# A change to a kernel

A Trainium2 kernel in raw Bass. Each change is traced through the code before it is run; then its result is given, and at the end why.

## The inputs

From the reference program:

~~~python
kernel_name = 'mk_vit_tower_d1_tok_img768_r4_f3a22c'
~~~

The reference program's inputs, by name, type and shape:

~~~text
x: float32 [8, 3, 96, 96]
L0_tok_w: float32 [192, 3, 8, 8]
L0_tok_b: float32 [192]
L0_attn_W_in: float32 [192, 902]
L0_attn_conv_w: float32 [512, 4]
L0_attn_conv_b: float32 [512]
L0_attn_dt_bias: float32 [6]
L0_attn_A_log: float32 [6]
L0_attn_D: float32 [6]
L0_attn_norm_w: float32 [384]
L0_attn_W_out: float32 [384, 192]
L0_ffn_ln1_w: float32 [192]
L0_ffn_ln1_b: float32 [192]
L0_ffn_ln2_w: float32 [192]
L0_ffn_ln2_b: float32 [192]
L0_ffn_attn_qkv_w: float32 [192, 576]
L0_ffn_attn_qkv_b: float32 [576]
L0_ffn_attn_proj_w: float32 [192, 192]
L0_ffn_attn_proj_b: float32 [192]
L0_ffn_w_g: float32 [192, 8]
L0_ffn_exp_fc_w: float32 [8, 192, 768]
L0_ffn_exp_fc_b: float32 [8, 1, 768]
L0_ffn_exp_proj_w: float32 [8, 768, 192]
L0_ffn_exp_proj_b: float32 [8, 1, 192]
~~~

## The kernel

This version passes the check below. Parts that the changes do not touch are left out, as marked.

~~~python
from contextlib import ExitStack
import concourse.bass as bass
from concourse import mybir
ALU = mybir.AluOpType
ACT = mybir.ActivationFunctionType
F32 = mybir.dt.float32
BF16 = mybir.dt.bfloat16
I32 = mybir.dt.int32
AX = mybir.AxisListType
IMAGES = 8
CHANNELS, SIDE, PATCH = 3, 96, 8
GRID = SIDE // PATCH
TOKENS = GRID * GRID
T = TOKENS // 2
TILES = 2 * IMAGES
D = 192
HALF = D // 2
NTOK = IMAGES * TOKENS
D_INNER = 2 * D
HEADS, HEAD = 6, 64
STATE = 64
NCH = (D_INNER + 2 * STATE) // 128
TAPS = 4
D_PROJ = 2 * D_INNER + 2 * STATE + HEADS
AHEADS, AHEAD = 12, 16
PAD = 32
GROUPS = AHEADS // 4
EXPERTS = 8
CAP = 360
CHUNK = CAP // 3
FF = 4 * D
FT = FF // 128
ROW = D + EXPERTS + 1
GATE0, TOKCOL = D, D + EXPERTS
SLOTS = EXPERTS * CAP
OUT_OF_RANGE = 8192.0
EPS = 1e-5
QMAX = 127.0
MAGIC = 12582912.0
assert CAP == int(2 * 1.25 * NTOK // EXPERTS) and CAP % 2 == 0 and NTOK == TILES * T
def tower(nc, a, out):
    with ExitStack() as ctx:
        def sb(name, shape, dt=F32):
            return ctx.enter_context(nc.sbuf_tensor(name, shape, dt))
        def over(arena, at, shape, dt=F32):
            names = "abcdef"[:len(shape) - 1]
            size = 1
            for n in shape[1:]:
                size *= n
            end = at + (size if dt == F32 else size // 2)
            view = arena[0:shape[0], at:end]
            if dt != F32:
                view = view.bitcast(dt)
            return view.rearrange(f"p ({' '.join(names)}) -> p {' '.join(names)}", **dict(zip(names, shape[1:]))), end
        def sem(name):
            return ctx.enter_context(nc.semaphore(name))
        xslots = nc.dram_tensor("xslots", [SLOTS, ROW], F32, kind="Internal").ap()
        ysum = nc.dram_tensor("ysum", [NTOK + CAP, D], F32, kind="Internal").ap()
        ps = ctx.enter_context(nc.psum_tensor("ps", [128, 8, 512], F32))
# ... lines 60 to 62 left out
        probs, n = over(arena_p, 0, [T, GROUPS, 4, 3, T])
        probsT, _ = over(arena_p, n, [T, GROUPS, 4, 3, T])
# ... lines 65 to 77 left out
        xd, _ = over(arena_q, 0, [T, TILES, ROW])
        ident = sb("ident", [128, 128])
        identb = sb("identb", [128, 128], BF16)
        r_le_t = sb("r_le_t", [T, T], BF16)
        r_gt_s = sb("r_gt_s", [T, T], BF16)
        r_lt_t = sb("r_lt_t", [T, T], BF16)
        onesb = sb("onesb", [T, T], BF16)
        onecol = sb("onecol", [128, 1])
        sumrow = sb("sumrow", [128, 128])
        causal = sb("causal", [T, 3, T])
        maskneg = sb("maskneg", [T, 3, T], BF16)
        minus_half = sb("minus_half", [T, TILES])
        revw = sb("revw", [T, TILES, EXPERTS])
        restart = sb("restart", [T, EXPERTS * 2 * TILES])
        win = sb("win", [HALF, 2, D_PROJ])
# ... lines 93 to 106 left out
        vb = sb("vb", [T, D])
# ... lines 108 to 153 left out
        yg = sb("yg", [128, 3, TOKENS])
        ysq = sb("ysq", [128, 3, TOKENS])
        msq = sb("msq", [T, 2])
        rms = sb("rms", [T, 2])
        xh = sb("xh", [T, 2, 2, D])
        xT = sb("xT", [HALF, 2, TOKENS])
        qs = sb("qs", [128, GROUPS, TOKENS])
        ks = sb("ks", [128, GROUPS, TOKENS])
        vaug = sb("vaug", [T, 2, AHEADS, PAD])
        smax = sb("smax", [T, 3, 4, 2])
        rden = sb("rden", [128, GROUPS, TOKENS])
        pvs = yg
        att = ysq
        x1 = sb("x1", [T, 2, D])
        xh2 = sb("xh2", [T, 2, D])
        x2 = sb("x2", [T, 2, D])
        x2T = sb("x2T", [HALF, 2, TOKENS])
        base = sb("base", [T, 2, D])
        lg = sb("lg", [T, TILES, EXPERTS])
        top = sb("top", [T, 2, TILES])
# ... lines 174 to 180 left out
        before = sb("before", [T, EXPERTS, 2 * TILES])
# ... lines 182 to 193 left out
        fill = sb("fill", [CHUNK, 3, ROW])
# ... lines 195 to 261 left out
        s_xT = sem("s_xT")
        s_q1 = sem("s_q1")
        s_k1 = sem("s_k1")
        s_q2 = sem("s_q2")
        s_k2 = sem("s_k2")
        s_v = sem("s_v")
        s_vaug = sem("s_vaug")
        s_s = sem("s_s")
        s_sub = sem("s_sub")
        s_exp = sem("s_exp")
        s_pT = sem("s_pT")
        s_pTe = sem("s_pTe")
        s_pv = sem("s_pv")
        s_ao = sem("s_ao")
        s_pvs = sem("s_pvs")
        s_sel = sem("s_sel")
        s_pr = sem("s_pr")
        s_x1 = sem("s_x1")
        s_base = sem("s_base")
        s_based = sem("s_based")
        s_var2 = sem("s_var2")
        s_rstd2 = sem("s_rstd2")
# ... lines 284 to 287 left out
        s_lgp = sem("s_lgp")
        s_lg = sem("s_lg")
        s_ln_step = sem("s_ln_step")
        s_max_step = sem("s_max_step")
        s_x1_step = sem("s_x1_step")
        s_ao_step = sem("s_ao_step")
        s_hot = sem("s_hot")
        s_pre = sem("s_pre")
        s_slot = sem("s_slot")
        s_pd = sem("s_pd")
        s_pe = sem("s_pe")
        s_gate = sem("s_gate")
        s_r_step = sem("s_r_step")
# ... lines 301 to 317 left out
        s_ex = [sem("s_ex0"), sem("s_ex1")]
        def bc(ap, n):
            return ap.unsqueeze(len(ap.shape)).to_broadcast(list(ap.shape) + [n])
        def bc_at(ap, at, n):
            v = ap.unsqueeze(at)
            s = list(v.shape)
            s[at] = n
            return v.to_broadcast(s)
        def imgs(t, i):
            return t[:, bass.ds(i * 2, 2), :]
        def tile(t, i, j):
            return t[:, bass.ds(i * 2 + j, 1), :].rearrange("t o d -> t (o d)")
        def run_slots(eng, slot):
            slot(0, 0, True, False)
            with eng.Fori(1, IMAGES - 2, 2) as i:
                slot(i, 1, False, False)
                slot(i + 1, 0, False, False)
            slot(7, 1, False, True)
        class Chain:
            def __init__(self, eng, s, i, per):
                self.eng, self.s, self.i, self.per, self.n = eng, s, i, per, 0
            def __call__(self, ins):
                self.n += 1
                ins.then_inc(self.s, 1)
                self.eng.wait_ge(self.s, self.i * self.per + self.n)
            def close(self):
                assert self.n == self.per, (self.n, self.per)
        block = ctx.enter_context(nc.Block())
        NPAR, NPART = 6, 14
        @block.sync
        def _(sp):
            def load(dst, src, s):
                sp.dma_start(dst, src).then_inc(s, 16)
# ... lines 351 to 372 left out
            def load_weights(e, p):
                load(fcw[:, p, :, :], a["L0_ffn_exp_fc_w"][e].rearrange("(c p) f -> p c f", p=HALF), s_ew[p])
                load(pjw[:, p, :, :], a["L0_ffn_exp_proj_w"][e].rearrange("(f p) d -> p f d", p=128), s_ew[p])
# ... lines 376 to 386 left out
            def load_rows(e, p):
                load(xs[:, p, :, :], xslots[bass.ds(e * CAP, CAP), :].rearrange("(c p) n -> p c n", p=CHUNK), s_ex[p])
# ... lines 389 to 404 left out
        def _(act):
            def load(dst, src, s):
                act.dma_start(dst, src).then_inc(s, 16)
            act_f = nc.scalar.activation
            for c in range(2):
                load(xin[:, c, NTOK // 2:], a["patches"][c * HALF:(c + 1) * HALF, NTOK // 2:], s_x)
            load(win_tok[:], a["patch_w"].rearrange("(c p) d -> p c d", p=HALF), s_w)
            for dst, name in ((tokb, "L0_tok_b"), (dtb, "L0_attn_dt_bias"), (alog, "L0_attn_A_log"),
                              (ln2w, "L0_ffn_ln2_w"), (ln2b, "L0_ffn_ln2_b"), (projb, "L0_ffn_attn_proj_b")):
                load(dst[:], a[name].rearrange("(o d) -> o d", o=1).to_broadcast(list(dst.shape)), s_w)
            act.wait_ge(s_w, 16 * 7)
            act_f(aexp[:], alog[:], ACT.Exp).then_inc(s_aexp, 1)
            act.wait_ge(s_rnd, 1)
            act_f(wqT[:].rearrange("p c k -> p (c k)"), rndw[:], ACT.Copy, bias=-MAGIC)
            act_f(xqT[:].rearrange("p c t -> p (c t)"), rnd, ACT.Copy, bias=-MAGIC).then_inc(s_q, 1)
            for b in range(IMAGES):
                act.wait_ge(s_hnT, b + 1)
                act_f(hnT[:, :, b * TOKENS:(b + 1) * TOKENS],
                      ps[0:HALF, b % 2, 0:2 * TOKENS].rearrange("k (c t) -> k c t", c=2), ACT.Copy).then_inc(s_hnTe, 1)
            act.wait_ge(s_dtT, 1)
            act_f(dtT[:].rearrange("h (n t) -> h n t", n=3), ps[0:HEADS, 2:5, 0:NTOK // 3], ACT.Copy).then_inc(s_dtTe, 1)
            act.wait_ge(s_dabs, 1)
            act_f(dexp[:], dabs[:], ACT.Exp, scale=-1.0).then_inc(s_dexp, 1)
            act.wait_ge(s_donep, 1)
            act_f(dlog[:], donep[:], ACT.Ln).then_inc(s_dlog, 1)
            def square(m):
                act.wait_ge(s_yg, m + 1)
                act_f(ysq[:], yg[:], ACT.Square).then_inc(s_ysq, 1)
            def ssm_slot(i, p, first, last):
                act.wait_ge(s_proj, i * 3 + 2)
                act.wait_ge(s_conv, i)
                act_f(xpad[:, 0:3, TAPS - 1:], ps[:, 1, 0:3 * TOKENS].rearrange("k (c t) -> k c t", c=3), ACT.Copy)
                act_f(xpad[:, 3, TAPS - 1:], ps[:, 2, 0:TOKENS], ACT.Copy).then_inc(s_xpad, 1)
                act.wait_ge(s_seg, i + 1)
                act.wait_ge(s_mix, i)
                act_f(decay[:].rearrange("s k h t -> s k (h t)"), ps[0:T, 5:8, 0:HEADS * T], ACT.Exp).then_inc(s_decay, 1)
                if not first:
                    square(i - 1)
                act.wait_ge(s_proj, i * 3 + 3)
                act_f(sz[:, p, :, :].rearrange("k c t -> k (c t)"), ps[:, 0, 0:3 * TOKENS], ACT.Silu).then_inc(s_z, 1)
                act.wait_ge(s_conv, i + 1)
                act_f(xc[:, p, :, :], conv[:], ACT.Silu).then_inc(s_xc, 1)
            run_slots(act, ssm_slot)
            square(IMAGES - 1)
            act.wait_ge(s_part, 16 * NPART)
            def enter_T(m):
                act.wait_ge(s_xhT, m + 1)
                for c in range(2):
                    ins = act_f(xT[:, c, :], ps[0:HALF, 4, c * TOKENS:(c + 1) * TOKENS], ACT.Identity,
                                bias=ln1b[:, c:c + 1], scale=ln1w[:, c:c + 1])
                ins.then_inc(s_xT, 1)
            def weighted(m):
                act.wait_ge(s_pv, m + 1)
                act_f(pvs[:].rearrange("p c t -> p (c t)"), ps[:, 7, 0:GROUPS * TOKENS], ACT.Copy).then_inc(s_pvs, 1)
            def att_x2(m):
                act.wait_ge(s_x2T, m + 1)
                act_f(x2T[:], ps[0:HALF, 4, 0:2 * TOKENS].rearrange("k (c t) -> k c t", c=2), ACT.Copy).then_inc(s_x2Te, 1)
            def logits(m):
                act.wait_ge(s_lgp, m + 1)
                act_f(imgs(lg, m), ps[0:T, 4, 0:2 * EXPERTS].rearrange("t (j e) -> t j e", j=2), ACT.Copy).then_inc(s_lg, 1)
            def att_slot(i, p, first, last):
                if not first:
                    weighted(i - 1)
                act.wait_ge(s_q1, i + 1)
                for c in range(GROUPS):
                    ins = act_f(qs[:, c, :], ps[:, 5, c * TOKENS:(c + 1) * TOKENS], ACT.Identity, bias=qkb[:, 0, c:c + 1])
                ins.then_inc(s_q2, 1)
                for r in range(3):
                    act.wait_ge(s_sub, i * 3 + (r + 1))
                    act_f(probs[:, r], probs[:, r], ACT.Exp).then_inc(s_exp, 1)
                    act.wait_ge(s_pT, i * 3 + (r + 1))
                    act_f(probsT[:, r].rearrange("s (b g) k t -> s b (g k t)", b=2),
                          ps[0:T, 5:7, 0:6 * T], ACT.Copy).then_inc(s_pTe, 1)
                    if r == 1 and not last:
                        enter_T(i + 1)
                if not first:
                    att_x2(i - 1)
                    logits(i - 1)
            enter_T(0)
            run_slots(act, att_slot)
            weighted(IMAGES - 1)
            att_x2(IMAGES - 1)
            logits(IMAGES - 1)
            act.wait_ge(s_pd, 1)
            act_f(pexp[:], pdiff[:], ACT.Exp).then_inc(s_pe, 1)
            def exp_slot(e, p, first, last):
                for f in range(FT):
                    if f == 0:
                        act.wait_ge(s_pj, e)
                    act.wait_ge(s_fc, e * FT + (f + 1))
                    act_f(hid[:, f, :], ps[:, 2 + (2 * p + f) % 4, 0:CAP], ACT.Gelu,
                          bias=fcb[:, bass.ds(e * FT + f, 1)]).then_inc(s_gelu, 1)
            run_slots(act, exp_slot)
        @block.gpsimd
        def _(pool):
# ... lines 500 to 507 left out
            g.memset(restart[:], 1.0)
            g.memset(fill[:], 0.0)
            g.memset(onesb[:], 1.0)
            g.memset(onecol[:], 1.0)
            g.memset(minus_half[:], -0.5)
            g.memset(xpad[:, :, 0:TAPS - 1], 0.0)
            g.memset(vaug[:], 1.0)
            g.memset(wqk[:], 0.0)
            g.memset(projw[:], 0.0)
            g.memset(sumrow[:], 0.0)
            g.memset(qkb[:], 0.0).then_inc(s_padb, 1)
            pool.wait_ge(s_padb, 1)
            for m in (ident, identb):
                g.affine_select(out=m[:], in_=m[:], compare_op=ALU.not_equal, fill=1.0, base=0,
                                pattern=[[-1, 128]], channel_multiplier=1)
            g.affine_select(out=sumrow[:], in_=sumrow[:], compare_op=ALU.not_equal, fill=1.0, base=-AHEAD,
                            pattern=[[-PAD, 4], [0, PAD]], channel_multiplier=1)
            g.affine_select(out=r_le_t[:], in_=r_le_t[:], compare_op=ALU.is_ge, fill=0.0, base=0,
                            pattern=[[1, T]], channel_multiplier=-1)
            g.affine_select(out=r_gt_s[:], in_=r_gt_s[:], compare_op=ALU.is_gt, fill=0.0, base=0,
                            pattern=[[-1, T]], channel_multiplier=1)
            g.affine_select(out=r_lt_t[:], in_=r_lt_t[:], compare_op=ALU.is_gt, fill=0.0, base=0,
                            pattern=[[1, T]], channel_multiplier=-1)
            g.affine_select(out=causal[:, 0:3:2, :], in_=causal[:, 0:3:2, :], compare_op=ALU.is_ge, fill=0.0,
                            base=0, pattern=[[0, 2], [1, T]], channel_multiplier=-1)
            g.affine_select(out=maskneg[:, 0:3:2, :], in_=maskneg[:, 0:3:2, :], compare_op=ALU.is_ge, fill=-1e30,
# ... lines 534 to 553 left out
            for k in range(2):
                for c in range(2):
                    src = wqkv[:, c, k * D:(k + 1) * D].rearrange("p (h d) -> p h d", d=AHEAD)
                    g.tensor_scalar(wqk[:, c, k, :, 0:AHEAD], src, 1.0 if k else scale, None, ALU.mult)
            g.tensor_scalar(qkb[:, 0, :], qkb[:, 0, :], scale, None, ALU.mult).then_inc(s_prep, 1)
            def pow_rms(m):
                pool.wait_ge(s_msq, m + 1)
                g.tensor_tensor(rms[:], msq[:], minus_half[:, 0:2], ALU.pow).then_inc(s_rms, 1)
            pool.wait_ge(s_as, 1)
            def ssm_slot(i, p, first, last):
                pool.wait_ge(s_seg, i)
                for k in range(3):
                    ins = g.tensor_tensor(amask[:, k], bc_at(bc_at(r_le_t[:], 1, HEADS), 1, 2),
                                          bc(asplit[:, k, bass.ds(i * 2, 2), :], T), ALU.mult)
                ins.then_inc(s_amask, 1)
                if not first:
                    pow_rms(i - 1)
            run_slots(pool, ssm_slot)
            pow_rms(IMAGES - 1)
            def rstd_ln(i):
                for n in range(2):
                    pool.wait_ge(s_var1, i * 2 + (n + 1))
                    g.tensor_tensor(rstd[:], veps[:], minus_half[:, 0:2], ALU.pow).then_inc(s_rstd1, 1)
            def after_attention(m):
                pool.wait_ge(s_x1, m + 1)
                pool.wait_ge(s_based, (m + 1) * 16)
                g.tensor_tensor(base[:], x1[:], imgs(h, m), ALU.add).then_inc(s_base, 1)
                pool.wait_ge(s_var2, m + 1)
                g.tensor_tensor(rstd[:], veps[:], minus_half[:, 0:2], ALU.pow).then_inc(s_rstd2, 1)
                pool.wait_ge(s_x2, m + 1)
                g.tensor_copy(xd[:, bass.ds(m * 2, 2), 0:D], x2[:]).then_inc(s_xd, 1)
            rstd_ln(0)
            g.iota(xd[:, :, TOKCOL].bitcast(I32), pattern=[[T, TILES]], base=0, channel_multiplier=1).then_inc(s_tokcol, 1)
            def att_slot(i, p, first, last):
                if not last:
                    rstd_ln(i + 1)
                if not first:
                    after_attention(i - 1)
            run_slots(pool, att_slot)
            after_attention(IMAGES - 1)
            pool.wait_ge(s_gate, 1)
            pool.wait_ge(s_slot, 1)
            pool.wait_ge(s_xd, IMAGES)
            pool.wait_ge(s_tokcol, 1)
# ... lines 598 to 603 left out
            pool.wait_ge(s_based, 16 * (IMAGES + 1))
            def exp_slot(e, p, first, last):
                pool.wait_ge(s_relay, e)
                pool.wait_ge(s_og, e + 1)
                pool.wait_ge(s_add, e * 48)
                g.tensor_tensor(sparep[:], onecol[0:1, :], onecol[0:1, :], ALU.mult).then_inc(s_relay, 1)
                for c in range(3):
                    g.indirect_dma_start(out=ysum[:, :],
                                         out_offset=bass.IndirectOffsetOnAxis(
                                             ap=xs[:, p, c, TOKCOL:TOKCOL + 1].bitcast(I32), axis=0),
                                         in_=og[:, p, c, :], in_offset=None, compute_op=ALU.add).then_inc(s_add, 16)
            run_slots(pool, exp_slot)
        @block.vector
        def _(dve):
            v = nc.vector
            dve.wait_ge(s_x, 16 * 4)
            v.tensor_reduce(absmax[0:HALF, 0:1], xin.rearrange("x c t -> x (c t)"), AX.X, ALU.max,
                            apply_absolute_value=True).then_inc(s_absmax, 1)
            dve.wait_ge(s_w, 16 * 7)
            v.tensor_reduce(absmax[0:HALF, 1:2], win_tok[:].rearrange("p j k -> p (j k)"), AX.X, ALU.max,
                            apply_absolute_value=True).then_inc(s_absmax, 1)
            dve.wait_ge(s_absall, 1)
            link = Chain(dve, s_a0, 0, 99)
# ... lines 627 to 653 left out
            for j in range(TILES):
                v.tensor_scalar(hn[:, j, :], h[:, j, :], mv_all[:, j, 0:1], rstd_all[:, j:j + 1],
                                ALU.subtract, ALU.mult).then_inc(s_hn, 1)
            dve.wait_ge(s_dtp, 1)
            link(v.tensor_tensor(dpre[:], ps[0:T, 5, 0:TILES * HEADS].rearrange("t (j h) -> t j h", h=HEADS),
# ... lines 659 to 680 left out
            def gate_y(m, q):
                step = Chain(dve, s_y_step, m, 1)
                dve.wait_ge(s_y, m + 1)
                for c in range(3):
                    ins = v.scalar_tensor_tensor(out=yg[:, c, :], in0=xc[:, q, c, :], scalar=dskip[:, c:c + 1],
                                                 in1=ps[:, 3, c * TOKENS:(c + 1) * TOKENS], op0=ALU.mult, op1=ALU.add)
                step(ins)
                v.tensor_tensor(yg[:], yg[:], sz[:, q], ALU.mult).then_inc(s_yg, 1)
            def residual(m):
                dve.wait_ge(s_wo, m + 1)
                v.tensor_scalar(msq[:], ps[0:T, 4, 400:402], 1.0 / D_INNER, EPS, ALU.mult, ALU.add).then_inc(s_msq, 1)
                dve.wait_ge(s_rms, m + 1)
                for j in range(2):
                    ins = v.scalar_tensor_tensor(out=tile(h, m, j), in0=ps[0:T, 4, j * D:(j + 1) * D],
                                                 scalar=rms[:, j:j + 1], in1=tile(h, m, j), op0=ALU.mult, op1=ALU.add)
                ins.then_inc(s_h1, 1)
            def ssm_slot(i, p, first, last):
                step = Chain(dve, s_conv_step, i, TAPS - 1)
                dve.wait_ge(s_xpad, i + 1)
# ... lines 700 to 725 left out
                dve.wait_ge(s_decay, i + 1)
                v.tensor_tensor(mix[:, p], decay[:], bc_at(cbm[:], 2, HEADS), ALU.mult).then_inc(s_mix, 1)
            run_slots(dve, ssm_slot)
            gate_y(IMAGES - 1, 1)
            residual(IMAGES - 1)
            def spread(step, src, s_var_):
                v.memset(spare[:], 0.0)
                v.bn_stats(stats[:, 0, :], src(0))
                step(v.bn_stats(stats[:, 1, :], src(1)))
                v.memset(spare[:], 0.0)
                v.bn_aggr(mv[:, 0, :], stats[:, 0, :])
                step(v.bn_aggr(mv[:, 1, :], stats[:, 1, :]))
                v.tensor_scalar_add(veps[:], mv[:, :, 1], EPS).then_inc(s_var_, 1)
            def normalise(src, dst, s_rstd_, count):
                dve.wait_ge(s_rstd_, count)
                for j in range(2):
                    ins = v.tensor_scalar(dst(j), src(j), mv[:, j, 0:1], rstd[:, j:j + 1], ALU.subtract, ALU.mult)
                return ins
            def enter(i, p):
                step = Chain(dve, s_ln_step, i, 5)
                spread(step, lambda j: tile(h, i, j), s_var1)
                step(normalise(lambda j: tile(h, i, j), lambda j: tile(u, i, j), s_rstd1, i * 2 + 1))
                spread(step, lambda j: tile(u, i, j), s_var1)
                normalise(lambda j: tile(u, i, j), lambda j: xh[:, p, j, :], s_rstd1, i * 2 + 2).then_inc(s_xh, 1)
                step.close()
            def softmax_shift(step, i, r):
                dve.wait_ge(s_s, i * 3 + (r + 1))
                if r < 2:
                    sc = ps[0:T, 2 * r:2 * r + 2, 0:6 * T].rearrange("t b (c s) -> t b c s", c=2)
                    own, both = sc[:, :, :, 0:T], sc[:, :, :, T:3 * T]
                    top4 = smax[:, r].rearrange("t (b c) j -> t b c j", b=2)
                    to = probs[:, r].rearrange("t (b c) k s -> t b c (k s)", b=2)
                else:
                    own, both, top4 = ps[0:T, 0:4, 0:T], ps[0:T, 0:4, T:3 * T], smax[:, r]
                    to = probs[:, r].rearrange("t g k s -> t g (k s)")
                v.tensor_reduce(top4[..., 0], own, AX.X, ALU.max)
                step(v.tensor_reduce(top4[..., 1], both, AX.X, ALU.max))
                v.tensor_tensor(to[..., 0:T], own, bc(top4[..., 0], T), ALU.subtract)
                v.tensor_tensor(to[..., T:3 * T], both, bc(top4[..., 1], 2 * T), ALU.subtract).then_inc(s_sub, 1)
            def attended(m):
                step = Chain(dve, s_ao_step, m, 1)
                dve.wait_ge(s_sel, m + 1)
                step(v.reciprocal(rden[:].rearrange("p c t -> p (c t)"), ps[:, 4, 0:GROUPS * TOKENS]))
                v.tensor_tensor(att[:], pvs[:], rden[:], ALU.mult).then_inc(s_ao, 1)
            def after_attention(m, between=None):
                step = Chain(dve, s_x1_step, m, 5)
                dve.wait_ge(s_pr, m + 1)
                step(v.tensor_tensor(x1[:], ps[0:T, 4, 0:2 * D].rearrange("t (j d) -> t j d", j=2),
                                     bc_at(projb[:], 1, 2), ALU.add))
                v.tensor_tensor(x1[:], x1[:], imgs(u, m), ALU.add).then_inc(s_x1, 1)
                dve.wait_ge(s_x1, m + 1)
                spread(step, lambda j: x1[:, j, :], s_var2)
                if between:
                    between()
                step(normalise(lambda j: x1[:, j, :], lambda j: xh2[:, j, :], s_rstd2, m + 1))
                step(v.tensor_tensor(xh2[:], xh2[:], bc_at(ln2w[:], 1, 2), ALU.mult))
                v.tensor_tensor(x2[:], xh2[:], bc_at(ln2b[:], 1, 2), ALU.add).then_inc(s_x2, 1)
                step.close()
            def att_slot(i, p, first, last):
                if not last:
                    enter(i + 1, 1 - p)
                dve.wait_ge(s_k1, i + 1)
                v.tensor_tensor(ks[:], ps[:, 6, 0:GROUPS * TOKENS].rearrange("p (c t) -> p c t", c=GROUPS),
                                bc(qkb[:, 1, :], TOKENS), ALU.add).then_inc(s_k2, 1)
                dve.wait_ge(s_v, i + 1)
                v.tensor_tensor(vaug[:, :, :, 0:AHEAD],
                                ps[0:T, 7, 0:2 * D].rearrange("t (j h d) -> t j h d", j=2, d=AHEAD),
                                bc_at(vb[:], 1, 2).rearrange("t j (h d) -> t j h d", d=AHEAD), ALU.add).then_inc(s_vaug, 1)
                if not first:
                    attended(i - 1)
                step = Chain(dve, s_max_step, i, 3)
                softmax_shift(step, i, 0)
                softmax_shift(step, i, 1)
                if first:
                    softmax_shift(step, i, 2)
                else:
                    after_attention(i - 1, lambda: softmax_shift(step, i, 2))
                step.close()
            dve.wait_ge(s_prep, 1)
            dve.wait_ge(s_part, 16 * NPART)
            dve.wait_ge(s_h1, IMAGES)
            enter(0, 0)
            run_slots(dve, att_slot)
            attended(IMAGES - 1)
            after_attention(IMAGES - 1)
            link = Chain(dve, s_r_step, 0, 99)
            dve.wait_ge(s_lg, IMAGES)
            src = lg
            for k in range(2):
# ... lines 815 to 819 left out
                if k == 0:
                    link(v.scalar_tensor_tensor(out=lg2[:], in0=hotb[:, 0], scalar=-3e38, in1=lg[:],
                                                op0=ALU.mult, op1=ALU.add))
                    src = lg2
            v.tensor_tensor(pdiff[:], top[:, 1, :], top[:, 0, :], ALU.subtract).then_inc(s_pd, 1)
            dve.wait_ge(s_pre, 1)
            prev = ps[0:T, 0, 0:2 * TILES * EXPERTS].rearrange("t (n e) -> t e n", e=EXPERTS)
# ... lines 827 to 846 left out
            link(v.tensor_tensor(g2[:], hotb[:, 1], bc(p2[:], EXPERTS), ALU.mult))
            v.tensor_tensor(xd[:, :, GATE0:GATE0 + EXPERTS], g1[:], g2[:], ALU.add).then_inc(s_gate, 1)
            def rows_out(e, p):
                dve.wait_ge(s_et, e + 1)
                for c in range(2):
                    ins = v.tensor_copy(xsT[:, p, c, :], ps[0:HALF, c, 0:CAP])
                ins.then_inc(s_ete, 1)
            rows_out(0, 0)
            dve.wait_ge(s_moeb, 16)
            def exp_slot(e, p, first, last):
                if not last:
                    rows_out(e + 1, 1 - p)
# ... lines 859 to 861 left out
                v.tensor_tensor(ob[:, 0:2, :], ps[0:CHUNK, 6, 0:2 * D].rearrange("s (c d) -> s c d", c=2),
                                bc_at(bias, 1, 2), ALU.add)
                v.tensor_tensor(ob[:, 2, :], ps[0:CHUNK, 7, 0:D], bias, ALU.add).then_inc(s_ob, 1)
                dve.wait_ge(s_ob, e + 1)
                dve.wait_ge(s_relay, e)
# ... lines 867 to 871 left out
        def _(pe):
# ... lines 873 to 906 left out
            def scan_out(m, q):
# ... lines 908 to 924 left out
                ins.then_inc(s_wo, 1)
            def ssm_slot(i, p, first, last):
                pe.wait_ge(s_dtx, i)
                pe.wait_ge(s_cbm, i)
                def project(bank, n, c0):
                    for c in range(n):
                        w = (c0 + c) * 128
                        for k in range(2):
                            ins = mm(ps[:, bank, c * TOKENS:(c + 1) * TOKENS], win[:, k, w:w + 128],
                                     hnT[:, k, bass.ds(i * TOKENS, TOKENS)], start=k == 0, stop=k == 1)
                    ins.then_inc(s_proj, 1)
# ... lines 936 to 959 left out
                mm(ps[0:T, 2, TOKENS:2 * TOKENS], xc[0:STATE, p, 3, 0:T], cT[:, :], start=True, stop=True)
                mm(ps[0:T, 2, 2 * TOKENS:2 * TOKENS + T], xc[0:STATE, p, 3, T:TOKENS], cT[:, T:TOKENS],
                   start=True, stop=True).then_inc(s_cb, 1)
            run_slots(pe, ssm_slot)
            scan_out(IMAGES - 1, 1)
            pe.wait_ge(s_prep, 1)
            pe.wait_ge(s_part, 16 * NPART)
            pe.wait_ge(s_h1, IMAGES)
            def weight_sums(m):
                pe.wait_ge(s_pvs, m + 1)
                mm(ps[:, 4, 0:GROUPS * TOKENS], sumrow[:], pvs[:].rearrange("p c t -> p (c t)"), start=True, stop=True
                   ).then_inc(s_sel, 1)
            def att_project(m):
                pe.wait_ge(s_ao, m + 1)
                for j in range(2):
                    for c in range(GROUPS):
                        ins = mm(ps[0:T, 4, j * D:(j + 1) * D], att[:, c, j * T:(j + 1) * T], projw[:, c, :],
                                 start=c == 0, stop=c == GROUPS - 1)
                ins.then_inc(s_pr, 1)
            def enter_T(m, p):
                pe.wait_ge(s_xh, m + 1)
                for c in range(2):
                    for j in range(2):
                        at = c * TOKENS + j * T
                        ins = tr(ps[0:HALF, 4, at:at + T], xh[:, p, j, c * HALF:(c + 1) * HALF], ident[0:T, 0:T])
                ins.then_inc(s_xhT, 1)
            def router_T(m):
                pe.wait_ge(s_x2, m + 1)
                for c in range(2):
                    for j in range(2):
                        at = c * TOKENS + j * T
                        ins = tr(ps[0:HALF, 4, at:at + T], x2[:, j, c * HALF:(c + 1) * HALF], ident[0:T, 0:T])
                ins.then_inc(s_x2T, 1)
            def router(m):
                pe.wait_ge(s_x2Te, m + 1)
                for j in range(2):
                    for c in range(2):
                        ins = mm(ps[0:T, 4, j * EXPERTS:(j + 1) * EXPERTS], x2T[:, c, j * T:(j + 1) * T], wg[:, c, :],
                                 start=c == 0, stop=c == 1)
                ins.then_inc(s_lgp, 1)
            rounds = [[(2 * r + n // 2, n % 2) for n in range(4)] for r in range(2)] + [[(n, 2) for n in range(4)]]
            def att_slot(i, p, first, last):
# ... lines 1002 to 1004 left out
                for k in range(2):
                    for c in range(GROUPS):
                        for f in range(2):
                            w = wqk[:, f, k, 4 * c:4 * c + 4, :].rearrange("p h d -> p (h d)")
                            ins = mm(ps[:, 5 + k, c * TOKENS:(c + 1) * TOKENS], w, xT[:, f, :], start=f == 0, stop=f == 1)
                    ins.then_inc(s_k1 if k else s_q1, 1)
                if not first:
                    pe.wait_ge(s_pvs, i)
                for j in range(2):
                    for f in range(2):
                        ins = mm(ps[0:T, 7, j * D:(j + 1) * D], xT[:, f, j * T:(j + 1) * T], wqkv[:, f, 2 * D:3 * D],
                                 start=f == 0, stop=f == 1)
                ins.then_inc(s_v, 1)
                if not first:
                    weight_sums(i - 1)
                def scores(r):
                    heads = 2 if r < 2 else 1
                    for bank in sorted({g for g, c in rounds[r]}):
                        mm(ps[0:T, bank, 0:heads * 3 * T].rearrange("t (c s) -> t c s", c=heads), identb[0:T, 0:T],
                           bc_at(maskneg[:].rearrange("t k s -> t (k s)"), 1, heads), start=True, stop=False)
                    for g, c in rounds[r]:
                        quad = slice(PAD * g, PAD * g + PAD)
                        at = c * 3 * T if r < 2 else 0
                        mm(ps[0:T, g, at:at + T], qs[quad, c, 0:T], ks[quad, c, 0:T], start=False, stop=False)
                        ins = mm(ps[0:T, g, at + T:at + 3 * T], qs[quad, c, T:TOKENS], ks[quad, c, :],
                                 start=False, stop=heads == 1 or c == 1)
                    ins.then_inc(s_s, 1)
                def turn(r):
                    pe.wait_ge(s_exp, i * 3 + (r + 1))
                    if r:
                        pe.wait_ge(s_pTe, i * 3 + r)
                    for n in range(4):
                        for k in range(3):
                            at = ((n % 2) * 3 + k) * T
                            ins = tr(ps[0:T, 5 + n // 2, at:at + T], probs[:, r, n, k, :], ident[0:T, 0:T])
                    ins.then_inc(s_pT, 1)
                def weigh(r):
                    pe.wait_ge(s_pTe, i * 3 + (r + 1))
                    for g, c in sorted(rounds[r], key=lambda head: head[1]):
                        n = rounds[r].index((g, c))
                        quad = slice(PAD * g, PAD * g + PAD)
                        at = c * TOKENS
                        mm(ps[quad, 7, at:at + TOKENS], vaug[:, 0, 4 * c + g, :],
                           probsT[:, r, n, 0:2, :].rearrange("s k t -> s (k t)"), start=True, stop=False)
                        ins = mm(ps[quad, 7, at + T:at + TOKENS], vaug[:, 1, 4 * c + g, :], probsT[:, r, n, 2, :],
                                 start=False, stop=True)
                    if r == 2:
                        ins.then_inc(s_pv, 1)
                pe.wait_ge(s_q2, i + 1)
                pe.wait_ge(s_k2, i + 1)
                scores(0)
                scores(1)
                if not first:
                    att_project(i - 1)
                turn(0)
                pe.wait_ge(s_sub, i * 3 + 2)
                scores(2)
                pe.wait_ge(s_vaug, i + 1)
                weigh(0)
                turn(1)
                if not first:
                    pe.wait_ge(s_x1, i)
                if not last:
                    enter_T(i + 1, 1 - p)
                weigh(1)
                turn(2)
                if not last:
                    pe.wait_ge(s_xT, i + 2)
                if not first:
                    router_T(i - 1)
                weigh(2)
                if not first:
                    router(i - 1)
            enter_T(0, 0)
            run_slots(pe, att_slot)
            weight_sums(IMAGES - 1)
            att_project(IMAGES - 1)
            pe.wait_ge(s_x1, IMAGES)
            router_T(IMAGES - 1)
            router(IMAGES - 1)
            pe.wait_ge(s_pd, 1)
            hot = hotb[:].rearrange("t k j e -> t (k j e)")
            mm(ps[0:T, 0, 0:2 * TILES * EXPERTS], r_lt_t[:], hot, start=True, stop=True)
            mm(ps[0:T, 1, 0:2 * TILES * EXPERTS], onesb[:], hot, start=True, stop=True).then_inc(s_pre, 1)
            def rows_in(e, p, n):
                pe.wait_ge(s_ex[p], n * 16)
                for c in range(2):
                    for k in range(3):
                        ins = tr(ps[0:HALF, c, k * CHUNK:(k + 1) * CHUNK], xs[:, p, k, c * HALF:(c + 1) * HALF],
                                 ident[0:CHUNK, 0:CHUNK])
                ins.then_inc(s_et, 1)
            pe.wait_ge(s_slot, 1)
            rows_in(0, 0, 1)
            def exp_slot(e, p, first, last):
                half = 1 if first else 4 if last else None
                n = half if half else (e + (1 if p else 2)) // 2
# ... lines 1101 to 1133 left out
_INS = ["x", "L0_tok_w", "L0_tok_b", "L0_attn_W_in", "L0_attn_conv_w", "L0_attn_conv_b", "L0_attn_dt_bias",
# ... lines 1135 to 1138 left out
_OUTS = [((IMAGES, TOKENS, D), "float32")]
def kernel(**inputs):
# ... lines 1141 to 1146 left out
    for name, x in _layouts({n: inputs[n] for n in _INS}).items():
        x = _np.ascontiguousarray(x)
        arrays[f"in_{name}_dram"] = x
        aps[name] = nc.dram_tensor(f"in_{name}_dram", x.shape, _mybir.dt.from_np(x.dtype), kind="ExternalInput").ap()
    shape, dtype = _OUTS[0]
    out = nc.dram_tensor("out_0_dram", shape, _mybir.dt.from_np(_np.dtype(dtype)), kind="ExternalOutput").ap()
# ... lines 1153 to 1156 left out
~~~

## The check

Each version is built for the chip and then run in the instruction-level simulator with its race detector on. The run must end, and the outputs must be finite and agree with the reference within bounds. A version can fail by a data race, a semaphore race, a deadlock, NaN or inf, wrong values, a read of memory that it has not written, or a refusal by the build. The simulator fills memory that was never written with NaN and refuses most reads of bytes that still belong to an earlier tile. The race detector takes semaphore waits and drains, with what follows from them, as order. Queue order serves between TensorE's matmuls and transposes, except in the row-tile case below; on another engine it does not order a compute instruction's write after an earlier compute instruction's read, whatever the distance. It also counts as data races, when nothing orders them, two engines on one PSUM bank and 32-partition quadrant, reads included; two matmuls from different row tiles of one tiling mode into one bank and quadrant; and two Pool instructions in which different Q7 cores both read or both write the same 16 partitions, the cores being counted from each operand's start partition. A wait on an engine's compute instruction covers its earlier compute instructions. Most reads of SBUF or PSUM bytes last written under another tensor's name are refused, padding included.

## Change 1, to the kernel above

~~~diff
--- before.py
+++ after.py
@@ -83,7 +83,6 @@
         r_lt_t = sb("r_lt_t", [T, T], BF16)
         onesb = sb("onesb", [T, T], BF16)
         onecol = sb("onecol", [128, 1])
-        sumrow = sb("sumrow", [128, 128])
         causal = sb("causal", [T, 3, T])
         maskneg = sb("maskneg", [T, 3, T], BF16)
         minus_half = sb("minus_half", [T, TILES])
@@ -159,10 +158,12 @@
         xT = sb("xT", [HALF, 2, TOKENS])
         qs = sb("qs", [128, GROUPS, TOKENS])
         ks = sb("ks", [128, GROUPS, TOKENS])
-        vaug = sb("vaug", [T, 2, AHEADS, PAD])
+        vpad = sb("vpad", [T, 2, AHEADS, PAD])
         smax = sb("smax", [T, 3, 4, 2])
-        rden = sb("rden", [128, GROUPS, TOKENS])
-        pvs = yg
+        sneg = sb("sneg", [T, 3, 4, 2])
+        psums = sb("psums", [T, 3, 4, 2])
+        rden = sb("rden", [T, 3, 4, 2])
+        rdenb = yg
         att = ysq
         x1 = sb("x1", [T, 2, D])
         xh2 = sb("xh2", [T, 2, D])
@@ -265,16 +266,18 @@
         s_q2 = sem("s_q2")
         s_k2 = sem("s_k2")
         s_v = sem("s_v")
-        s_vaug = sem("s_vaug")
+        s_vpad = sem("s_vpad")
         s_s = sem("s_s")
-        s_sub = sem("s_sub")
+        s_max = sem("s_max")
         s_exp = sem("s_exp")
         s_pT = sem("s_pT")
         s_pTe = sem("s_pTe")
         s_pv = sem("s_pv")
         s_ao = sem("s_ao")
-        s_pvs = sem("s_pvs")
-        s_sel = sem("s_sel")
+        s_psum = sem("s_psum")
+        s_rden = sem("s_rden")
+        s_rdenp = sem("s_rdenp")
+        s_rdenb = sem("s_rdenb")
         s_pr = sem("s_pr")
         s_x1 = sem("s_x1")
         s_base = sem("s_base")
@@ -291,6 +294,7 @@
         s_max_step = sem("s_max_step")
         s_x1_step = sem("s_x1_step")
         s_ao_step = sem("s_ao_step")
+        s_rden_step = sem("s_rden_step")
         s_hot = sem("s_hot")
         s_pre = sem("s_pre")
         s_slot = sem("s_slot")
@@ -453,9 +457,9 @@
                     ins = act_f(xT[:, c, :], ps[0:HALF, 4, c * TOKENS:(c + 1) * TOKENS], ACT.Identity,
                                 bias=ln1b[:, c:c + 1], scale=ln1w[:, c:c + 1])
                 ins.then_inc(s_xT, 1)
-            def weighted(m):
-                act.wait_ge(s_pv, m + 1)
-                act_f(pvs[:].rearrange("p c t -> p (c t)"), ps[:, 7, 0:GROUPS * TOKENS], ACT.Copy).then_inc(s_pvs, 1)
+            def spread_inverses(m):
+                act.wait_ge(s_rdenp, m + 1)
+                act_f(rdenb[:].rearrange("p c t -> p (c t)"), ps[:, 0, 0:GROUPS * TOKENS], ACT.Copy).then_inc(s_rdenb, 1)
             def att_x2(m):
                 act.wait_ge(s_x2T, m + 1)
                 act_f(x2T[:], ps[0:HALF, 4, 0:2 * TOKENS].rearrange("k (c t) -> k c t", c=2), ACT.Copy).then_inc(s_x2Te, 1)
@@ -463,26 +467,36 @@
                 act.wait_ge(s_lgp, m + 1)
                 act_f(imgs(lg, m), ps[0:T, 4, 0:2 * EXPERTS].rearrange("t (j e) -> t j e", j=2), ACT.Copy).then_inc(s_lg, 1)
             def att_slot(i, p, first, last):
-                if not first:
-                    weighted(i - 1)
                 act.wait_ge(s_q1, i + 1)
                 for c in range(GROUPS):
                     ins = act_f(qs[:, c, :], ps[:, 5, c * TOKENS:(c + 1) * TOKENS], ACT.Identity, bias=qkb[:, 0, c:c + 1])
                 ins.then_inc(s_q2, 1)
-                for r in range(3):
-                    act.wait_ge(s_sub, i * 3 + (r + 1))
-                    act_f(probs[:, r], probs[:, r], ACT.Exp).then_inc(s_exp, 1)
+                def weights(r):
+                    act.wait_ge(s_max, i * 3 + (r + 1))
+                    for n in range(4):
+                        bank, at = (2 * r + n // 2, n % 2 * 3 * T) if r < 2 else (n, 0)
+                        act_f(probs[:, r, n, 0, :], ps[0:T, bank, at:at + T], ACT.Exp, bias=sneg[:, r, n, 0:1])
+                        ins = act_f(probs[:, r, n, 1:3, :].rearrange("t k s -> t (k s)"),
+                                    ps[0:T, bank, at + T:at + 3 * T], ACT.Exp, bias=sneg[:, r, n, 1:2])
+                    ins.then_inc(s_exp, 1)
+                def turned(r):
                     act.wait_ge(s_pT, i * 3 + (r + 1))
                     act_f(probsT[:, r].rearrange("s (b g) k t -> s b (g k t)", b=2),
                           ps[0:T, 5:7, 0:6 * T], ACT.Copy).then_inc(s_pTe, 1)
-                    if r == 1 and not last:
-                        enter_T(i + 1)
+                weights(0)
+                weights(1)
+                turned(0)
+                if not last:
+                    enter_T(i + 1)
+                turned(1)
+                weights(2)
+                turned(2)
+                spread_inverses(i)
                 if not first:
                     att_x2(i - 1)
                     logits(i - 1)
             enter_T(0)
             run_slots(act, att_slot)
-            weighted(IMAGES - 1)
             att_x2(IMAGES - 1)
             logits(IMAGES - 1)
             act.wait_ge(s_pd, 1)
@@ -511,17 +525,14 @@
             g.memset(onecol[:], 1.0)
             g.memset(minus_half[:], -0.5)
             g.memset(xpad[:, :, 0:TAPS - 1], 0.0)
-            g.memset(vaug[:], 1.0)
+            g.memset(vpad[:], 0.0)
             g.memset(wqk[:], 0.0)
             g.memset(projw[:], 0.0)
-            g.memset(sumrow[:], 0.0)
             g.memset(qkb[:], 0.0).then_inc(s_padb, 1)
             pool.wait_ge(s_padb, 1)
             for m in (ident, identb):
                 g.affine_select(out=m[:], in_=m[:], compare_op=ALU.not_equal, fill=1.0, base=0,
                                 pattern=[[-1, 128]], channel_multiplier=1)
-            g.affine_select(out=sumrow[:], in_=sumrow[:], compare_op=ALU.not_equal, fill=1.0, base=-AHEAD,
-                            pattern=[[-PAD, 4], [0, PAD]], channel_multiplier=1)
             g.affine_select(out=r_le_t[:], in_=r_le_t[:], compare_op=ALU.is_ge, fill=0.0, base=0,
                             pattern=[[1, T]], channel_multiplier=-1)
             g.affine_select(out=r_gt_s[:], in_=r_gt_s[:], compare_op=ALU.is_gt, fill=0.0, base=0,
@@ -585,10 +596,10 @@
             rstd_ln(0)
             g.iota(xd[:, :, TOKCOL].bitcast(I32), pattern=[[T, TILES]], base=0, channel_multiplier=1).then_inc(s_tokcol, 1)
             def att_slot(i, p, first, last):
+                if not first:
+                    after_attention(i - 1)
                 if not last:
                     rstd_ln(i + 1)
-                if not first:
-                    after_attention(i - 1)
             run_slots(pool, att_slot)
             after_attention(IMAGES - 1)
             pool.wait_ge(s_gate, 1)
@@ -748,25 +759,32 @@
                 spread(step, lambda j: tile(u, i, j), s_var1)
                 normalise(lambda j: tile(u, i, j), lambda j: xh[:, p, j, :], s_rstd1, i * 2 + 2).then_inc(s_xh, 1)
                 step.close()
-            def softmax_shift(step, i, r):
+            def maxima(i, r):
+                step = Chain(dve, s_max_step, i * 3 + r, 1)
                 dve.wait_ge(s_s, i * 3 + (r + 1))
                 if r < 2:
                     sc = ps[0:T, 2 * r:2 * r + 2, 0:6 * T].rearrange("t b (c s) -> t b c s", c=2)
                     own, both = sc[:, :, :, 0:T], sc[:, :, :, T:3 * T]
                     top4 = smax[:, r].rearrange("t (b c) j -> t b c j", b=2)
-                    to = probs[:, r].rearrange("t (b c) k s -> t b c (k s)", b=2)
                 else:
                     own, both, top4 = ps[0:T, 0:4, 0:T], ps[0:T, 0:4, T:3 * T], smax[:, r]
-                    to = probs[:, r].rearrange("t g k s -> t g (k s)")
                 v.tensor_reduce(top4[..., 0], own, AX.X, ALU.max)
                 step(v.tensor_reduce(top4[..., 1], both, AX.X, ALU.max))
-                v.tensor_tensor(to[..., 0:T], own, bc(top4[..., 0], T), ALU.subtract)
-                v.tensor_tensor(to[..., T:3 * T], both, bc(top4[..., 1], 2 * T), ALU.subtract).then_inc(s_sub, 1)
+                v.tensor_scalar(sneg[:, r], smax[:, r], -1.0, None, ALU.mult).then_inc(s_max, 1)
+            def weight_sums(i, r):
+                dve.wait_ge(s_exp, i * 3 + (r + 1))
+                v.tensor_reduce(psums[:, r, :, 0], probs[:, r, :, 0, :], AX.X, ALU.add)
+                return v.tensor_reduce(psums[:, r, :, 1], probs[:, r, :, 1:3, :].rearrange("t g k s -> t g (k s)"),
+                                       AX.X, ALU.add)
+            def inverses(i):
+                step = Chain(dve, s_rden_step, i, 1)
+                step(weight_sums(i, 2))
+                v.reciprocal(rden[:], psums[:]).then_inc(s_rden, 1)
             def attended(m):
-                step = Chain(dve, s_ao_step, m, 1)
-                dve.wait_ge(s_sel, m + 1)
-                step(v.reciprocal(rden[:].rearrange("p c t -> p (c t)"), ps[:, 4, 0:GROUPS * TOKENS]))
-                v.tensor_tensor(att[:], pvs[:], rden[:], ALU.mult).then_inc(s_ao, 1)
+                dve.wait_ge(s_pv, m + 1)
+                dve.wait_ge(s_rdenb, m + 1)
+                v.tensor_tensor(att[:].rearrange("p c t -> p (c t)"), ps[:, 7, 0:GROUPS * TOKENS],
+                                rdenb[:].rearrange("p c t -> p (c t)"), ALU.mult).then_inc(s_ao, 1)
             def after_attention(m, between=None):
                 step = Chain(dve, s_x1_step, m, 5)
                 dve.wait_ge(s_pr, m + 1)
@@ -784,23 +802,26 @@
             def att_slot(i, p, first, last):
                 if not last:
                     enter(i + 1, 1 - p)
+                if not first:
+                    attended(i - 1)
                 dve.wait_ge(s_k1, i + 1)
                 v.tensor_tensor(ks[:], ps[:, 6, 0:GROUPS * TOKENS].rearrange("p (c t) -> p c t", c=GROUPS),
                                 bc(qkb[:, 1, :], TOKENS), ALU.add).then_inc(s_k2, 1)
                 dve.wait_ge(s_v, i + 1)
-                v.tensor_tensor(vaug[:, :, :, 0:AHEAD],
+                v.tensor_tensor(vpad[:, :, :, 0:AHEAD],
                                 ps[0:T, 7, 0:2 * D].rearrange("t (j h d) -> t j h d", j=2, d=AHEAD),
-                                bc_at(vb[:], 1, 2).rearrange("t j (h d) -> t j h d", d=AHEAD), ALU.add).then_inc(s_vaug, 1)
-                if not first:
-                    attended(i - 1)
-                step = Chain(dve, s_max_step, i, 3)
-                softmax_shift(step, i, 0)
-                softmax_shift(step, i, 1)
+                                bc_at(vb[:], 1, 2).rearrange("t j (h d) -> t j h d", d=AHEAD), ALU.add).then_inc(s_vpad, 1)
+                maxima(i, 0)
+                maxima(i, 1)
+                def third():
+                    weight_sums(i, 0)
+                    weight_sums(i, 1)
+                    maxima(i, 2)
                 if first:
-                    softmax_shift(step, i, 2)
+                    third()
                 else:
-                    after_attention(i - 1, lambda: softmax_shift(step, i, 2))
-                step.close()
+                    after_attention(i - 1, third)
+                inverses(i)
             dve.wait_ge(s_prep, 1)
             dve.wait_ge(s_part, 16 * NPART)
             dve.wait_ge(s_h1, IMAGES)
@@ -965,10 +986,6 @@
             pe.wait_ge(s_prep, 1)
             pe.wait_ge(s_part, 16 * NPART)
             pe.wait_ge(s_h1, IMAGES)
-            def weight_sums(m):
-                pe.wait_ge(s_pvs, m + 1)
-                mm(ps[:, 4, 0:GROUPS * TOKENS], sumrow[:], pvs[:].rearrange("p c t -> p (c t)"), start=True, stop=True
-                   ).then_inc(s_sel, 1)
             def att_project(m):
                 pe.wait_ge(s_ao, m + 1)
                 for j in range(2):
@@ -1009,14 +1026,12 @@
                             ins = mm(ps[:, 5 + k, c * TOKENS:(c + 1) * TOKENS], w, xT[:, f, :], start=f == 0, stop=f == 1)
                     ins.then_inc(s_k1 if k else s_q1, 1)
                 if not first:
-                    pe.wait_ge(s_pvs, i)
+                    pe.wait_ge(s_ao, i)
                 for j in range(2):
                     for f in range(2):
                         ins = mm(ps[0:T, 7, j * D:(j + 1) * D], xT[:, f, j * T:(j + 1) * T], wqkv[:, f, 2 * D:3 * D],
                                  start=f == 0, stop=f == 1)
                 ins.then_inc(s_v, 1)
-                if not first:
-                    weight_sums(i - 1)
                 def scores(r):
                     heads = 2 if r < 2 else 1
                     for bank in sorted({g for g, c in rounds[r]}):
@@ -1044,9 +1059,9 @@
                         n = rounds[r].index((g, c))
                         quad = slice(PAD * g, PAD * g + PAD)
                         at = c * TOKENS
-                        mm(ps[quad, 7, at:at + TOKENS], vaug[:, 0, 4 * c + g, :],
+                        mm(ps[quad, 7, at:at + TOKENS], vpad[:, 0, 4 * c + g, :],
                            probsT[:, r, n, 0:2, :].rearrange("s k t -> s (k t)"), start=True, stop=False)
-                        ins = mm(ps[quad, 7, at + T:at + TOKENS], vaug[:, 1, 4 * c + g, :], probsT[:, r, n, 2, :],
+                        ins = mm(ps[quad, 7, at + T:at + TOKENS], vpad[:, 1, 4 * c + g, :], probsT[:, r, n, 2, :],
                                  start=False, stop=True)
                     if r == 2:
                         ins.then_inc(s_pv, 1)
@@ -1057,27 +1072,36 @@
                 if not first:
                     att_project(i - 1)
                 turn(0)
-                pe.wait_ge(s_sub, i * 3 + 2)
-                scores(2)
-                pe.wait_ge(s_vaug, i + 1)
-                weigh(0)
-                turn(1)
                 if not first:
                     pe.wait_ge(s_x1, i)
                 if not last:
                     enter_T(i + 1, 1 - p)
+                pe.wait_ge(s_exp, i * 3 + 2)
+                scores(2)
+                pe.wait_ge(s_vpad, i + 1)
+                weigh(0)
+                turn(1)
+                if not last:
+                    pe.wait_ge(s_xT, i + 2)
+                if not first:
+                    router_T(i - 1)
                 weigh(1)
                 turn(2)
-                if not last:
-                    pe.wait_ge(s_xT, i + 2)
-                if not first:
-                    router_T(i - 1)
+                if not first:
+                    router(i - 1)
+                pe.wait_ge(s_rden, i + 1)
+                for c in range(GROUPS):
+                    for j in range(2):
+                        at = c * TOKENS + j * T
+                        if c < 2:
+                            four = rden[:].rearrange("t r (m c) j -> t (r m) c j", c=2)[:, 0:4, c, j]
+                        else:
+                            four = rden[:, 2, :, j]
+                        ins = mm(ps[:, 0, at:at + T], bc(four, PAD), ident[0:T, 0:T], start=True, stop=True)
+                ins.then_inc(s_rdenp, 1)
                 weigh(2)
-                if not first:
-                    router(i - 1)
             enter_T(0, 0)
             run_slots(pe, att_slot)
-            weight_sums(IMAGES - 1)
             att_project(IMAGES - 1)
             pe.wait_ge(s_x1, IMAGES)
             router_T(IMAGES - 1)
~~~

### Trace

**Step 1: the diff by hunk.**
- SBUF names: `sumrow`, `vaug` and `pvs` go. `vpad`, `sneg` and `psums` come, `rden` becomes `[T, 3, 4, 2]`, and `rdenb` aliases `yg`.
- Semaphores: `s_vaug`, `s_sub`, `s_pvs` and `s_sel` go. `s_vpad`, `s_max`, `s_psum`, `s_rden`, `s_rdenp`, `s_rdenb` and `s_rden_step` come.
- ACT: `weighted` is replaced by `spread_inverses` (bank 0 to `rdenb`). The Exp now reads score banks directly with bias `sneg`, and the slot is reordered.
- Pool: `vpad` is zeroed and the `sumrow` setup goes. In `att_slot`, `after_attention(i - 1)` now precedes `rstd_ln(i + 1)`.
- DVE: `maxima`, `weight_sums`, `inverses` and a new `attended` reading bank 7. `attended` moves ahead of the `ks` add.
- PE: `weight_sums` goes, the wait before V becomes `s_ao`, the transposes move, and six matmuls of broadcast `rden` go into bank 0.

**Step 2: storage and new names.** `vpad` is fully written by `g.memset(vpad[:], 0.0)` and then partly by the V add. `sneg[:, r]` is written whole from `smax[:, r]`, after both reduces are covered by `step`. `psums` has both last indices written for r = 0, 1, 2 before `reciprocal`. `rdenb` is written whole (432 columns) by ACT before `attended` reads it under the same tensor. `s_psum` is unused. `sneg`, `psums` and the new `rden` hold 24 floats a partition each, and `vpad` has the shape of `vaug`, so space does not grow meaningfully. No fault here.

**Step 3: are the new matmul operands legal and correctly ordered?** `bc(four, PAD)` gives `[72, 4, 32]`, which is 128 columns, against the 72-by-72 identity. Each output is 72 columns at `c * 144 + j * 72`, ending at 432, inside bank 0. For c < 2, `rden` index n of round r is head group `2r + n // 2`, chunk `n % 2`. The split `(m c)` merged as `(r m)` gives groups 0 to 3, strides 8 and 4 merging to a step of 4. For c = 2 the slice `rden[:, 2, :, j]` has group as its index. The mapping agrees with `rounds`.

**Step 4: slot 0 score banks.** Does the Exp collide with another engine? `maxima(0, 0)` reads banks 0 and 1, and `weights(0)` waits `s_max >= 1`. `maxima(0, 1)` reads banks 2 and 3 meanwhile, which are different banks. `weights(1)` waits `s_max >= 2`. PE rewrites banks 0 to 3 in `scores(2)` only after `s_exp >= 2`, whose last Exp covers the earlier ones and which itself follows both maxima. `weights(2)` waits `s_max >= 3`. These accesses are closed by those waits.

**Step 5: slot 0 bank 0 reuse.** The inverse matmuls wait `s_rden >= 1`. DVE gives that after `weight_sums(0, 2)`, which waits `s_exp >= 3`, so both readers of bank 0 are finished. ACT copies it after `s_rdenp >= 1`. Slot 1's `scores(0)` waits `s_q2 >= 2`, which ACT raises after that copy. Ordered.

**Step 6: slot 0 progress.** PE runs `turn(0)` on `s_exp >= 1`, then `enter_T(1)` on `s_xh >= 2`, then `scores(2)` on `s_exp >= 2`. ACT runs `weights(0)`, `weights(1)`, `turned(0)`, `enter_T(1)`, `turned(1)`, `weights(2)`, `turned(2)`, `spread_inverses(0)`. ACT needs `s_pT >= 1`, `s_xhT >= 2`, `s_pT >= 2` in that order, and PE produces them in that order. DVE's `enter(1)` needs `s_rstd1` 3 and 4. Pool in slot 0 skips `after_attention` because `first` is true, and `rstd_ln(1)` supplies them. Slot 0 can finish on all four engines.

**Step 7: slot 1, the reordered Pool queue.** Who lets `rstd_ln(2)` start? Pool now runs `after_attention(0)` first, whose first line is `pool.wait_ge(s_x1, m + 1)`, that is `s_x1 >= 1`. The only printed increment of `s_x1` is in DVE's `after_attention(0)`: `v.tensor_tensor(x1[:], x1[:], imgs(u, m), ALU.add).then_inc(s_x1, 1)`. DVE calls that in slot 1, near the slot's end, since slot 0 took the `first` branch with `third()`.

DVE's slot 1 begins with `enter(2, ...)`. Its first `spread` raises `s_var1` to 5. Then `normalise` executes `dve.wait_ge(s_rstd1, i * 2 + 1)` with i = 2, that is 5.

**Step 8: values of `s_rstd1`.** `rstd_ln(0)` leaves 2 and slot 0's `rstd_ln(1)` leaves 4. The fifth increment comes from `rstd_ln(2)`, which sits behind the Pool wait on `s_x1 >= 1`. So DVE holds at `s_rstd1 >= 5` with value 4, and Pool holds at `s_x1 >= 1` with value 0. Neither wait can be met by a third engine: ACT and PE print no increment of either name. Before the change, Pool issued `rstd_ln(2)` first, which let DVE pass `enter(2)`. The DVE side of the cycle, `enter(i + 1, 1 - p)` at the top of the slot, was not moved.

**Step 9: the other engines.** PE in slot 1 stops at `pe.wait_ge(s_ao, i)`, since `attended(0)` lies behind the stuck `enter(2)`. ACT can evacuate Q on `s_q1 >= 2`, then stops on `s_max >= 4`. Neither stop breaks the cycle.

**Step 10: could a race come first?** ACT's slot 1 write of `qs` waits `s_q1 >= 2`, and PE's slot 0 scores precede that matmul with in-order completion, as the Trainium skill's TensorE page states. Slot 0's `weigh(2)` writes bank 7 while no other engine reads it, as DVE's `vpad` add was awaited by `s_vpad`. K's bank 6 in slot 1 follows `s_pTe >= 3`, waited in `weigh(2)`. Partly omitted `att_slot` lines on PE are not needed for this. No earlier race appears.

**Step 11: weighing.** The numerics and banks examined hold through slot 0. The Pool/DVE cycle in slot 1 is fixed by queue order and occurs on every schedule: DVE needs `s_rstd1 >= 5` before it can raise `s_x1`, and Pool needs `s_x1 >= 1` before it can raise `s_rstd1` to 5. The forecast is a deadlock at the second image of the attention loop.

Verdict before the run: it deadlocks (chance of passing: 2 in 100).

### Result

The version was refused by the build.

~~~text
AssertionError: matmul: the stationary operand (lhsT) lowers to [[24, 72], [4, 4], [0, 32]], which must be a [K, M] pattern with exactly one free dimension (got 3 dims including the partition dim); slice or rearrange lhsT so its free dims merge (the compiler back end: "RHS AP can only have one free dimension")
  line 892, in tower: @block.tensor
  line 1104, in _: run_slots(pe, att_slot)
  line 335, in run_slots: slot(0, 0, True, False)
  line 1100, in att_slot: ins = mm(ps[:, 0, at:at + T], bc(four, PAD), ident[0:T, 0:T], start=True, stop=True)
~~~

## Trying a fix

The build objects to `bc(four, PAD)` as `lhsT` at line 1100: 72 partitions of step 24, then free dims `[4, 4]` and `[0, 32]`. Steps 4 and 0 cannot merge, while a stationary operand takes one free dimension. Step 3 wrongly accepted it; the change added this matmul. One matmul per group needs only `[0, 32]` and writes that group's quadrant, as `weigh` already does, with no new storage. Two cycles stand behind it. Steps 7 and 8 hold: Pool's `rstd_ln(i + 1)` must again precede `after_attention(i - 1)`. On ACT, `spread_inverses(1)` waits `s_rdenp >= 2` before `att_x2(0)`, but PE's `router(0)` waits `s_x2Te >= 1` before the matmuls that raise `s_rdenp`. Moving the ACT copy after `logits` also puts it before the final `att_project` reuses bank 4.

~~~diff
--- before.py
+++ after.py
@@ -492,8 +492,8 @@
                 weights(2)
                 turned(2)
-                spread_inverses(i)
                 if not first:
                     att_x2(i - 1)
                     logits(i - 1)
+                spread_inverses(i)
             enter_T(0)
             run_slots(act, att_slot)
@@ -597,8 +597,8 @@
             g.iota(xd[:, :, TOKCOL].bitcast(I32), pattern=[[T, TILES]], base=0, channel_multiplier=1).then_inc(s_tokcol, 1)
             def att_slot(i, p, first, last):
-                if not first:
-                    after_attention(i - 1)
                 if not last:
                     rstd_ln(i + 1)
+                if not first:
+                    after_attention(i - 1)
             run_slots(pool, att_slot)
             after_attention(IMAGES - 1)
@@ -1091,12 +1091,11 @@
                     router(i - 1)
                 pe.wait_ge(s_rden, i + 1)
-                for c in range(GROUPS):
-                    for j in range(2):
-                        at = c * TOKENS + j * T
-                        if c < 2:
-                            four = rden[:].rearrange("t r (m c) j -> t (r m) c j", c=2)[:, 0:4, c, j]
-                        else:
-                            four = rden[:, 2, :, j]
-                        ins = mm(ps[:, 0, at:at + T], bc(four, PAD), ident[0:T, 0:T], start=True, stop=True)
+                for r in range(3):
+                    for n, (g, c) in enumerate(rounds[r]):
+                        for j in range(2):
+                            at = c * TOKENS + j * T
+                            ins = mm(ps[PAD * g:PAD * g + PAD, 0, at:at + T],
+                                     rden[:, r, n, j:j + 1].to_broadcast([T, PAD]), ident[0:T, 0:T],
+                                     start=True, stop=True)
                 ins.then_inc(s_rdenp, 1)
                 weigh(2)
~~~

Each new stationary operand has one free dimension of 32 columns, and the 24 matmuls write every group, chunk and half once, so all 432 columns in four quadrants are filled. Pool now serves `enter` first, and ACT serves `router` before it waits for the inverses, which opens both cycles. The remaining risks are a zero-step operand being refused and a race in the reordered slots; the walked waits cover bank 0, bank 4 and bank 7, so a pass is likely. Chance of passing: 80 in 100.

The patched version passed the check.

The pass confirms that the 24 matmuls with one 32-column free dimension are accepted and that no deadlock or race remains in the check; the patched version was not run on a chip. The patch cures the refusal. It replaces the six wide matmuls by 24 narrow ones, takes back the change's Pool order and moves the ACT copy; the rest of the change stays. What the move of the copy settles for bank 4 is the read by `logits(6)`: the final `att_project` waits for `s_ao`, which follows `s_rdenb` and so the copy in either order, but only with the copy behind `logits(6)` does that wait also cover the read of bank 4. The two cycles never showed in a run, and neither queue reorder was tested alone, so the need for each rests on the printed waits.

## Why change 1 failed

The rule comes from the build's message: a matmul's stationary operand must be a [K, M] pattern with exactly one free dimension. Before the change, the denominators went through `sumrow[:]`, a whole `[128, 128]` tile whose single free dimension is contiguous.

The runs showed no second fault, but the code holds two cycles as well. Their rule is that a queue must not hold, behind a wait, the instruction that this wait depends on through another engine. The old Pool order, with `rstd_ln(i + 1)` first, kept to it.

On a chip. The build refuses this version, so no program exists and nothing reaches a chip.

The trace in hindsight. Step 3 went wrong. It called `bc(four, PAD)` "128 columns" and checked only the output columns and the mapping, without trying to merge the free dimensions. The printed `wqk` operand shows the contrast: `rearrange("p h d -> p (h d)")` merges them. The forecast in step 11 therefore named a deadlock that the build never let the version reach.

The Pool/DVE cycle of steps 7 and 8 follows from the printed waits, but it was not run. The patched version does not have it.

Step 6 traced only slot 0, and step 9 looked no further than the first stops of ACT and PE. So the trace missed the cycle between ACT's `spread_inverses(i)` and PE's `router(i - 1)`, which was not run either and which the patched version does not have.

To carry over. When a change feeds a matmul a broadcast or strided stationary operand, write out its [step, count] pairs and check that the free dimensions merge into one, before tracing any waits; a right total column count does not show it.
